# A change to a kernel

A Trainium2 kernel in raw Bass. Each change is traced through the code before it is run; then its result is given, and at the end why.

## The inputs

From the reference program:

~~~python
kernel_name = 'mk_audio_tower_d1_tok_audfeat768_r4_106b0e'
~~~

The reference program's inputs, by name, type and shape:

~~~text
x: float32 [16, 750, 192]
L0_attn_Wq: float32 [192, 192]
L0_attn_bq: float32 [192]
L0_attn_Wk: float32 [192, 192]
L0_attn_bk: float32 [192]
L0_attn_Wv: float32 [192, 192]
L0_attn_bv: float32 [192]
L0_attn_Wp: float32 [192, 192]
L0_attn_bp: float32 [192]
L0_ffn_weights_in: float32 [21, 192]
L0_ffn_weights_out: float32 [21, 192]
~~~

## The kernel

This version passes the check below. Parts that the changes do not touch are left out, as marked.

~~~python
import concourse.bass as bass
from concourse import mybir
from contextlib import ExitStack
def audio_tower_kernel(nc, x, Wq, bq, Wk, bk, Wv, bv, Wp, bp, W_in, W_out, out):
    F32, F32R = mybir.dt.float32, mybir.dt.float32r
    ALU = mybir.AluOpType
    ACT = mybir.ActivationFunctionType
    AX = mybir.AxisListType
    NBATCH, ROWS, D = x.shape
    SEGMENT, DILATION = 128, 2
    SEGTOK = SEGMENT // DILATION
    NTOK = -(-ROWS // SEGMENT) * SEGTOK
    P = 128
    NT = NTOK // P
    LAST = (ROWS - (NT - 1) * P * DILATION + DILATION - 1) // DILATION
    HD = 16
    HEADS = D // HD
    CH = D // 2
    GH = CH // HD
    NODES = W_in.shape[0]
    XD = D + NODES
    LEAVES = 32
    PAIRS = NBATCH // 2
    BANK = 512
    PAD = 256
    SCALE = float(D) ** -0.5
    EPS = 1e-5
    TREE_STEPS = 11
    A0 = 128
    B0 = D - A0
    SETUP_LOADS = 22
    STEPS_AT_END = 5.0
    ctx = ExitStack()
    with ctx:
        def sb(name, shape, dt=F32):
            return ctx.enter_context(nc.sbuf_tensor(name, shape, dt))
        def sem(name):
            return ctx.enter_context(nc.semaphore(name))
        ident = sb("ident", [P, P])
        head_mask = sb("head_mask", [CH, CH])
        w_nat = sb("w_nat", [CH, 3, 2, 2 * A0])
        w_hi = sb("w_hi", [P, 2, 3 * D], F32R)
        w_lo = sb("w_lo", [P, 2, 3 * D], F32R)
        wp_nat = sb("wp_nat", [CH, 2, D])
        wp_ext = sb("wp_ext", [CH, 2, XD])
        w_in = sb("w_in", [NODES, D])
        w_in_sum = sb("w_in_sum", [NODES, 1])
        w_in_mean = sb("w_in_mean", [NODES, 1])
        w_in_c = sb("w_in_c", [NODES, D])
        router = sb("router", [CH, 2, NODES])
        bq_raw = sb("bq_raw", [64, D])
        bq_round = sb("bq_round", [64, D], F32R)
        bq_split = sb("bq_split", [64, D], F32R)
        ones_r = sb("ones_r", [64, P], F32R)
        bk_col = sb("bk_col", [CH, 2])
        bv_col = sb("bv_col", [CH, 2])
        bp_col = sb("bp_col", [CH, 2])
        bp_row = sb("bp_row", [1, XD])
        head_share = sb("head_share", [1, CH])
        bv_diag = sb("bv_diag", [CH, 2, CH])
        m_const = sb("m_const", [CH, 2, XD])
        w_out_raw = sb("w_out_raw", [P, D])
        w_out_round = sb("w_out_round", [P, D], F32R)
        w_out_split = sb("w_out_split", [P, D], F32R)
        minus_half = sb("minus_half", [P, NT])
        x_tok = [sb(f"x_tok{i}", [P, NT, XD + 1]) for i in range(2)]
        x_ch = sb("x_ch", [CH, 2, NT, P + NODES])
        s_max = sb("s_max", [P, NT])
        seg_p = sb("seg_p", [P, NT, SEGTOK])
        seg_pt = sb("seg_pt", [P, NT, P])
# ... lines 71 to 83 left out
        k_sum = sb("k_sum", [CH, 2])
# ... lines 85 to 109 left out
        psum = ctx.enter_context(nc.psum_tensor("psum", [P, 8 * BANK], F32))
        def bank(b, n=1):
            return psum[:, b * BANK:(b + n) * BANK]
        def tiles_in(b, width):
            return bank(b, 2).rearrange("p (t c) -> p t c", c=PAD)[:, 0:NT, 0:width]
# ... lines 115 to 118 left out
        SW = P + NODES
# ... lines 120 to 126 left out
        q_ch_ps = [bank(3 + c) for c in range(2)]
        mix_ps = bank(5)[0:CH, 0:2 * XD].rearrange("p (g c) -> p g c", c=XD)
        out_ps = tiles_in(1, XD)
        const_built, tiles_cleared = sem("const_built"), sem("tiles_cleared")
        weights_loaded, w_transposed, wp_transposed = sem("weights_loaded"), sem("w_transposed"), sem("wp_transposed")
        setup_dve, router_ready = sem("setup_dve"), sem("router_ready")
        router_t_done, wp_router_done, bp_router_done = sem("router_t_done"), sem("wp_router_done"), sem("bp_router_done")
        m_const_done, const_ready = sem("m_const_done"), sem("const_ready")
        x_loaded = [sem("x_loaded0"), sem("x_loaded1")]
        x_ch_done, x_ch_copied = sem("x_ch_done"), sem("x_ch_copied")
        s_done, s_max_done, x_router_copied, s_shifted = sem("s_done"), sem("s_max_done"), sem("x_router_copied"), sem("s_shifted")
        seg_exp_done, seg_pt_done, seg_pt_copied = sem("seg_exp_done"), sem("seg_pt_done"), sem("seg_pt_copied")
# ... lines 139 to 152 left out
        gelu_done, coef_high_done, coef_done = sem("gelu_done"), sem("coef_high_done"), sem("coef_done")
# ... lines 154 to 157 left out
        def wait(eng, semaphore, count):
            if not (isinstance(count, int) and count <= 0):
                eng.wait_ge(semaphore, count)
        def wait_first(eng, semaphore, count):
            eng.wait_ge(semaphore, count)
            eng.nop().then_inc(wait_passed, 1)
        def schedule(eng, slot, looped=PAIRS - 1):
            slot(None, None, (0, 0), None)
            slot(None, (0, 0), (0, 1), None)
            slot((0, 0), (0, 1), (1, 0), None)
            slot((0, 1), (1, 0), (1, 1), None)
            with eng.Fori(1, looped) as j:
                slot((j, 0), (j, 1), (j + 1, 0), j - 1)
                slot((j, 1), (j + 1, 0), (j + 1, 1), None)
            for j in range(looped, PAIRS - 1):
                slot((j, 0), (j, 1), (j + 1, 0), j - 1)
                slot((j, 1), (j + 1, 0), (j + 1, 1), None)
            last = PAIRS - 1
            slot((last, 0), (last, 1), None, last - 1)
            slot((last, 1), None, None, None)
            slot(None, None, None, last)
        def number(batch):
            return 2 * batch[0] + batch[1]
# ... lines 181 to 183 left out
        block = ctx.enter_context(nc.Block())
        @block.sync
        def _(sp):
            for m, w in enumerate((Wq, Wv, Wk)):
                rows = w.rearrange("(h o) i -> o h i", h=2)
                sp.dma_start(w_nat[:, m, :, 0:D], rows).then_inc(weights_loaded, 16)
                sp.dma_start(w_nat[:, m, :, D:2 * A0], rows[:, :, A0:D]).then_inc(weights_loaded, 16)
            sp.dma_start(wp_nat[:, :, :], Wp.rearrange("(h o) i -> o h i", h=2)).then_inc(weights_loaded, 16)
            sp.dma_start(w_in[:, :], W_in).then_inc(weights_loaded, 16)
            for col, b in ((bk_col, bk), (bv_col, bv), (bp_col, bp)):
                sp.dma_start(col[:, :], b.rearrange("(g c) -> c g", g=2),
                             allow_slow_non_contiguous=True).then_inc(weights_loaded, 16)
            sp.dma_start(bp_row[0:1, 0:D], bp.rearrange("(a c) -> a c", a=1)).then_inc(weights_loaded, 16)
            sp.wait_ge(tiles_cleared, 4)
            for part in (0, 32):
                sp.dma_start(bq_raw[part:part + 1, :], bq.rearrange("(a c) -> a c", a=1)).then_inc(weights_loaded, 16)
            first = NODES // 2
            for s in range(4):
                at = s * LEAVES
                sp.dma_start(w_out_raw[at:at + NODES - 1, :], W_out[1:NODES, :]).then_inc(weights_loaded, 16)
                sp.dma_start(w_out_raw[at + NODES - 1:at + NODES - 1 + NODES - first, :],
                             W_out[NODES - 1:NODES, :].to_broadcast([NODES - first, D])).then_inc(weights_loaded, 16)
            def load_x(batch):
                j, p = batch
                rows = x[bass.ds(number(batch), 1), :, :].rearrange("a r c -> (a r) c")
                whole = rows[0:(NT - 1) * P * DILATION, :].rearrange("(t q s) c -> q t s c", q=P, s=DILATION)
                sp.dma_start(x_tok[p][:, 0:NT - 1, 0:D], whole[:, :, 0, :]).then_inc(x_loaded[p], 16)
                rest = rows[(NT - 1) * P * DILATION:ROWS, :].rearrange("(q s) c -> q s c", s=DILATION)
                sp.dma_start(x_tok[p][0:LAST, NT - 1, 0:D], rest[:, 0, :]).then_inc(x_loaded[p], 16)
            load_x((0, 0))
            load_x((0, 1))
            def store(pair):
                sp.wait_ge(result_done, pair + 1)
                dst = out[bass.ds(2 * pair, 2), :, :].rearrange("a (t q) c -> q (a t) c", q=P)
                sp.dma_start(dst, result[:, :, :]).then_inc(stored, 16)
            def slot(b, n, m, pair):
                if n is not None and not (isinstance(n[0], int) and n[0] + 1 >= PAIRS):
                    sp.wait_ge(h_done, number(n) + 1)
                    load_x((n[0] + 1, n[1]))
                if pair is not None:
                    store(pair)
            schedule(sp, slot, looped=PAIRS - 2)
            sp.wait_ge(stored, 16 * PAIRS)
        @block.gpsimd
        def _(pool):
            nc.gpsimd.memset(x_tok[0][:, :, :], 0.0).then_inc(tiles_cleared, 1)
            nc.gpsimd.memset(x_tok[1][:, :, :], 0.0).then_inc(tiles_cleared, 1)
            nc.gpsimd.memset(bq_raw[:, :], 0.0).then_inc(tiles_cleared, 1)
            nc.gpsimd.memset(w_out_raw[:, :], 0.0).then_inc(tiles_cleared, 1)
            nc.gpsimd.memset(ident[:, :], 0.0).then_inc(const_built, 1)
            nc.gpsimd.memset(head_mask[:, :], float(HD) ** -0.5).then_inc(const_built, 1)
            pool.wait_ge(const_built, 2)
            nc.gpsimd.affine_select(out=ident[:, :], in_=ident[:, :], compare_op=ALU.not_equal, fill=1.0,
                                    base=0, pattern=[[-1, P]], channel_multiplier=1).then_inc(const_built, 1)
            heads = head_mask[:, :].rearrange("p (g c) -> p g c", c=HD)
            nc.gpsimd.affine_select(out=heads, in_=heads, compare_op=ALU.is_ge, fill=0.0, base=0,
                                    pattern=[[-HD, GH], [0, HD]], channel_multiplier=1).then_inc(const_built, 1)
            pool.wait_ge(const_built, 4)
            nc.gpsimd.affine_select(out=heads, in_=heads, compare_op=ALU.is_ge, fill=0.0, base=HD - 1,
                                    pattern=[[HD, GH], [0, HD]], channel_multiplier=-1).then_inc(const_built, 1)
            nc.gpsimd.memset(ones_r[:, :].bitcast(F32), 1.0).then_inc(const_built, 1)
            nc.gpsimd.memset(head_share[:, :], 1.0 / HEADS).then_inc(const_built, 1)
            nc.gpsimd.memset(minus_half[:, :], -0.5).then_inc(const_built, 1)
            nc.gpsimd.memset(coef[:, :, :], 0.0).then_inc(const_built, 1)
            nc.gpsimd.memset(seg_pt[:, :, :], 0.0).then_inc(const_built, 1)
            pool.wait_ge(const_built, 10)
            pool.wait_ge(x_loaded[0], 32)
            for i in range(2):
                nc.gpsimd.memset(x_tok[i][:, :, XD:XD + 1], 1.0).then_inc(const_built, 1)
            HALF = NODES // 2
            flat_logits = logits[:, :, :, :].rearrange("p b t n -> p (b t) n")
            def step(pair, k, instruction):
                instruction.then_inc(tree_step, 1)
                wait_first(pool, tree_step, TREE_STEPS * pair + k if isinstance(pair, int) else pair * TREE_STEPS + k)
            def twice(a):
                return a.unsqueeze(3).to_broadcast([P, 2 * NT, a.shape[2], 2])
# ... lines 260 to 282 left out
            def slot(b, n, m, pair):
                if pair is not None:
                    tree_paths(pair)
                if pair is not None:
                    tree_coefficients(pair)
                if n is not None:
                    wait_first(pool, moments1_done, NT * (number(n) + 1))
                    nc.gpsimd.tensor_scalar(var1[:, :], moments1[:, :, 1], EPS, None, ALU.add).then_inc(var1_done, 1)
                    pool.wait_ge(var1_done, number(n) + 1)
                    nc.gpsimd.tensor_tensor(rstd1[:, :], var1[:, :], minus_half[:, :], ALU.pow).then_inc(rstd1_done, 1)
                if pair is not None:
                    split_coefficients(pair)
                if b is not None:
                    pool.wait_ge(q_rsum_done, number(b) + 1)
                    wait(pool, q_ch_done, 2 * number(b))
                    by_head = q_norm[:, :, :].rearrange("p t (h c) -> p t h c", c=HD)
                    nc.gpsimd.tensor_tensor(by_head, q_exp[:, :, :].rearrange("p t (h c) -> p t h c", c=HD),
                                            q_rsum[:, :, :].unsqueeze(3).to_broadcast([P, NT, HEADS, HD]),
                                            ALU.mult).then_inc(q_norm_done, 1)
                if n is not None:
                    pool.wait_ge(y_high_done, number(n) + 1)
                    high = y_split[:, :, 0:D]
                    nc.gpsimd.tensor_tensor(y_split[:, :, D:2 * A0].bitcast(F32R), y[:, :, A0:D],
                                            high[:, :, A0:D], ALU.subtract).then_inc(y_split_done, 1)
                    nc.gpsimd.tensor_tensor(y_split[:, :, 2 * A0:3 * P].bitcast(F32R), y[:, :, 0:A0],
                                            high[:, :, 0:A0], ALU.subtract).then_inc(y_split_done, 1)
                if b is not None:
                    wait_first(pool, moments2_done, NT * (number(b) + 1))
                    nc.gpsimd.tensor_scalar(var2[:, :], moments2[:, :, 1], EPS, None, ALU.add).then_inc(var2_done, 1)
                    pool.wait_ge(var2_done, number(b) + 1)
                    nc.gpsimd.tensor_tensor(rstd2[:, :], var2[:, :], minus_half[:, :], ALU.pow).then_inc(rstd2_done, 1)
                    pool.wait_ge(rstd2_done, number(b) + 1)
                    wait(pool, gelu_done, b[0])
                    nc.gpsimd.tensor_tensor(logits[:, b[1], :, :], h2_ext[:, b[1], :, D:XD],
                                            rstd2[:, :].unsqueeze(2).to_broadcast([P, NT, NODES]),
                                            ALU.mult).then_inc(logits_done, 1)
            schedule(pool, slot)
        @block.scalar
        def _(act):
            def slot(b, n, m, pair):
                if b is not None:
                    for c in range(3):
                        act.wait_ge(yt_done, 3 * number(b) + c + 1)
                        nc.scalar.activation(yt[:, c, :], yt_ps[c][:, 0:NT * P], ACT.Copy).then_inc(yt_copied, 1)
                if m is not None:
                    for c in range(2):
                        act.wait_ge(x_ch_done, 2 * number(m) + c + 1)
                        nc.scalar.activation(x_ch[:, c, :, 0:P],
                                             x_ch_ps[c][0:CH, 0:NT * P].rearrange("p (t c) -> p t c", c=P),
                                             ACT.Copy).then_inc(x_ch_copied, 1)
                if n is not None:
                    act.wait_ge(seg_rz_done, number(n) + 1)
                    for t in range(NT):
                        nc.scalar.activation(h_ext[n[1]][:, t, :], h_ps[:, t, 0:XD], ACT.Copy,
                                             scale=seg_rz[:, t:t + 1]).then_inc(h_copied, 1)
                if pair is not None:
                    act.wait_ge(logits_done, 2 * pair + 2)
                    wait(act, coef_done, pair)
                    nc.scalar.activation(gelu[:, :, :], logits[:, :, :, :].rearrange("p b t n -> p (b t) n"),
                                         ACT.Gelu).then_inc(gelu_done, 1)
                if b is not None:
                    act.wait_ge(k_shift_done, number(b) + 1)
                    for g in range(2):
                        nc.scalar.activation(k_exp[:, g, :], k_ps[g][0:CH, 0:NT * P], ACT.Exp,
# ... lines 347 to 376 left out
        def _(dve):
            steps = [0]
            def step(instruction):
                steps[0] += 1
                instruction.then_inc(setup_dve, 1)
                dve.wait_ge(setup_dve, steps[0])
            dve.wait_ge(weights_loaded, 16 * SETUP_LOADS)
            step(nc.vector.tensor_reduce(w_in_sum[:, :], w_in[:, :], AX.X, ALU.add))
            step(nc.vector.tensor_scalar(w_in_mean[:, :], w_in_sum[:, :], 1.0 / D, None, ALU.mult))
            nc.vector.tensor_scalar(w_in_c[:, :], w_in[:, :], w_in_mean[:, 0:1], None, ALU.subtract).then_inc(router_ready, 1)
            w_ps = bank(0, 3).rearrange("p (m c) -> p m c", c=BANK)[:, :, 0:2 * D].rearrange("p m (a o) -> p a m o", a=2)
            dve.wait_ge(w_transposed, 1)
            for a in range(2):
                nc_hi = w_hi[:, a, :].rearrange("p (m o) -> p m o", m=3)
                step(nc.vector.tensor_copy(nc_hi, w_ps[:, a]))
                step(nc.vector.tensor_tensor(w_lo[:, a, :].rearrange("p (m o) -> p m o", m=3), w_ps[:, a],
                                             nc_hi.bitcast(F32), ALU.subtract))
            dve.wait_ge(wp_transposed, 1)
            step(nc.vector.tensor_copy(wp_ext[:, :, 0:D], bank(3)[0:CH, 0:2 * D].rearrange("p (g c) -> p g c", g=2)))
            step(nc.vector.tensor_copy(bq_round[:, :], bq_raw[:, :]))
            step(nc.vector.tensor_copy(bq_split[0:32, :], bq_round[0:32, :].bitcast(F32)))
            step(nc.vector.tensor_tensor(bq_split[32:64, :], bq_raw[32:64, :], bq_round[32:64, :].bitcast(F32), ALU.subtract))
            step(nc.vector.tensor_copy(w_out_round[:, :], w_out_raw[:, :]))
            step(nc.vector.tensor_copy(w_out_split[0:64, :], w_out_round[0:64, :].bitcast(F32)))
            step(nc.vector.tensor_tensor(w_out_split[64:P, :], w_out_raw[64:P, :], w_out_round[64:P, :].bitcast(F32), ALU.subtract))
            dve.wait_ge(router_t_done, 1)
            router_ps = bank(4)[0:CH, 0:2 * NODES].rearrange("p (g n) -> p g n", g=2)
            nc.vector.tensor_copy(router[:, :, :], router_ps).then_inc(router_ready, 1)
            step(nc.vector.tensor_copy(x_ch[:, :, :, P:P + NODES],
                                       router_ps.unsqueeze(2).to_broadcast([CH, 2, NT, NODES])))
            dve.wait_ge(wp_router_done, 1)
            step(nc.vector.tensor_copy(wp_ext[:, :, D:XD], bank(5)[0:CH, 0:2 * NODES].rearrange("p (g n) -> p g n", g=2)))
            dve.wait_ge(bp_router_done, 1)
            step(nc.vector.tensor_copy(bp_row[0:1, D:XD], bank(6)[0:1, 0:NODES]))
            for g in range(2):
                step(nc.vector.tensor_scalar(bv_diag[:, g, :], head_mask[:, :], bv_col[:, g:g + 1], None, ALU.mult))
            nc.vector.tensor_copy(k_sum[:, :], bk_col[:, :]).then_inc(router_ready, 1)
            dve.wait_ge(m_const_done, 1)
            step(nc.vector.tensor_copy(m_const[:, :, :], bank(7)[0:CH, 0:2 * XD].rearrange("p (g c) -> p g c", g=2)))
            nc.vector.nop().then_inc(const_ready, 1)
            def by_head(a):
                return a.rearrange("p t (h c) -> p t h c", c=HD)
            def seg_half(s):
                return slice(s * SEGTOK, (s + 1) * SEGTOK)
            def moments(source, stats, stats_done, result_, result_done_, count):
                for t in range(NT):
                    nc.vector.bn_stats(stats[:, t, :], source[:, t, 0:D]).then_inc(stats_done, 1)
                wait_first(dve, stats_done, NT * count)
                for t in range(NT):
                    nc.vector.bn_aggr(result_[:, t, :], stats[:, t, :]).then_inc(result_done_, 1)
            def slot(b, n, m, pair):
# ... lines 428 to 477 left out
                if m is not None:
# ... lines 479 to 484 left out
                    for s in range(2):
                        h = seg_half(s)
                        nc.vector.tensor_tensor(seg_p[h, :, :], s_ps[h, :, h],
                                                s_max[h, :].unsqueeze(2).to_broadcast([SEGTOK, NT, SEGTOK]),
                                                ALU.subtract).then_inc(s_shifted, 1)
                if m is not None:
                    dve.wait_ge(seg_pt_done, nm + 1)
                    dve.wait_ge(x_router_copied, nm + 1)
                    for s in range(2):
                        h = seg_half(s)
                        nc.vector.tensor_copy(seg_pt[h, :, h], seg_pt_ps[:, :, h]).then_inc(seg_pt_copied, 1)
                if pair is not None:
                    dve.wait_ge(ffn_done, pair + 1)
# ... lines 498 to 500 left out
                if b is not None:
                    dve.wait_ge(out_done, NT * (nb + 1))
                    wait(dve, logits_done, nb - 1)
                    wait(dve, result_done, b[0])
                    nc.vector.tensor_tensor(h2_ext[:, b[1], :, :], out_ps, h_ext[b[1]][:, :, :], ALU.add).then_inc(h2_done, 1)
                    dve.wait_ge(h2_done, nb + 1)
                    moments(h2_ext[:, b[1]], stats2, stats2_done, moments2, moments2_done, nb + 1)
            schedule(dve, slot)
        @block.tensor
        def _(pe):
            pe.wait_ge(weights_loaded, 16 * SETUP_LOADS)
            pe.wait_ge(const_built, 12)
            for m in range(3):
                for a in range(2):
                    for h in range(2):
                        at = a * D + h * CH
                        last = nc.tensor.transpose(bank(m)[:, at:at + CH], w_nat[:, m, h, a * A0:(a + 1) * A0], ident[0:CH, 0:CH])
            last.then_inc(w_transposed, 1)
            for e in range(2):
                for h in range(2):
                    at = e * D + h * CH
                    last = nc.tensor.transpose(bank(3)[0:CH, at:at + CH], wp_nat[:, h, e * CH:(e + 1) * CH], ident[0:CH, 0:CH])
            last.then_inc(wp_transposed, 1)
            pe.wait_ge(router_ready, 1)
            for g in range(2):
                last = nc.tensor.transpose(bank(4)[0:CH, g * NODES:(g + 1) * NODES], w_in_c[:, g * CH:(g + 1) * CH],
                                           ident[0:NODES, 0:NODES])
            last.then_inc(router_t_done, 1)
            pe.wait_ge(router_ready, 2)
            for e in range(2):
                for h in range(2):
                    last = nc.tensor.matmul(bank(5)[0:CH, e * NODES:(e + 1) * NODES], wp_nat[:, h, e * CH:(e + 1) * CH],
                                            router[:, h, :], start=(h == 0), stop=(h == 1))
            last.then_inc(wp_router_done, 1)
            for h in range(2):
                last = nc.tensor.matmul(bank(6)[0:1, 0:NODES], bp_col[:, h:h + 1], router[:, h, :], start=(h == 0), stop=(h == 1))
            last.then_inc(bp_router_done, 1)
            pe.wait_ge(router_ready, 3)
            for g in range(2):
                o = bank(7)[0:CH, g * XD:(g + 1) * XD]
                nc.tensor.matmul(o, bv_diag[:, g, :], wp_ext[:, g, :], start=True, stop=False)
                last = nc.tensor.matmul(o, head_share[0:1, :], bp_row[0:1, :], start=False, stop=True)
            last.then_inc(m_const_done, 1)
            pe.wait_ge(const_ready, 1)
            HIGH_A, B_CHUNK, LOW_A = range(3)
            passes = [(HIGH_A, w_hi, 0), (HIGH_A, w_lo, 0), (LOW_A, w_hi, 0), (B_CHUNK, w_hi, 1), (B_CHUNK, w_lo, 1)]
            def transposes(out_, tiles, width):
                for t, tile in enumerate(tiles):
                    last_ = nc.tensor.transpose(out_[0:width, t * P:(t + 1) * P], tile, ident[:, :])
                return last_
            def slot(b, n, m, pair):
# ... lines 552 to 560 left out
                def queries_and_values(t):
                    for i, (c, w, a) in enumerate(passes):
                        last_ = nc.tensor.matmul(qv_ps[:, t, 0:2 * D], yt[:, c, t * P:(t + 1) * P], w[:, a, 0:2 * D],
                                                 start=(i == 0), stop=(i == len(passes) - 1))
                        if i == 0:
                            nc.tensor.matmul(qv_ps[:, t, 0:D], ones_r[:, :], bq_split[:, :],
                                             start=False, stop=False, skip_group_check=True)
                    last_.then_inc(qv_done, 1)
                def scores(t):
                    for c in range(2):
                        last_ = nc.tensor.matmul(s_ps[:, t, :], x_ch[:, c, t, 0:P], x_ch[:, c, t, :],
                                                 start=(c == 0), stop=(c == 1))
                    last_.then_inc(s_done, 1)
                def query_transposes(g):
                    transposes(q_ch_ps[g], [q_norm[:, t, g * CH:(g + 1) * CH] for t in range(NT)], CH).then_inc(q_ch_done, 1)
                def mixed(t):
                    for g in range(2):
                        last_ = nc.tensor.matmul(out_ps[:, t, :], q_ch[:, g, t * P:(t + 1) * P], mix[:, g, :],
                                                 start=(g == 0), stop=(g == 1))
                    last_.then_inc(out_done, 1)
                if b is not None:
                    pe.wait_ge(y_split_done, 2 * (nb + 1))
                    for c in range(3):
                        if c == 2 and b[1] == 1:
                            wait(pe, result_done, b[0])
                        transposes(yt_ps[c], [y_split[:, t, c * P:(c + 1) * P] for t in range(NT)], P).then_inc(yt_done, 1)
                if m is not None:
                    pe.wait_ge(x_loaded[m[1]], 32 * (m[0] + 1))
                    for c in range(2):
                        transposes(x_ch_ps[c], [x_tok[m[1]][:, t, c * CH:(c + 1) * CH] for t in range(NT)], CH).then_inc(x_ch_done, 1)
                if n is not None:
                    pe.wait_ge(seg_pt_copied, 2 * (nn + 1))
                    wait(pe, h2_done, nn - 1)
                    for t in range(NT):
                        last_ = nc.tensor.matmul(h_ps[:, t, :], seg_pt[:, t, :], x_tok[n[1]][:, t, :], start=True, stop=True)
                    last_.then_inc(h_done, 1)
                if b is not None:
                    pe.wait_ge(yt_copied, 3 * (nb + 1))
                    keys(0)
                    keys(1)
                    if m is not None:
                        pe.wait_ge(x_ch_copied, 2 * (nm + 1))
                    for t in range(NT):
                        queries_and_values(t)
                if m is not None:
                    pe.wait_ge(x_ch_copied, 2 * (nm + 1))
                    if pair is not None:
                        scores(0)
                if b is not None:
                    pe.wait_ge(k_exp_done, 2 * (nb + 1))
                    for t in range(NT):
                        for g in range(2):
# ... lines 613 to 642 left out
                if b is not None:
                    pe.wait_ge(q_ch_copied, 2 * (nb + 1))
                    pe.wait_ge(mix_ready, 2 * (nb + 1))
                    if n is not None:
                        pe.wait_ge(h_copied, NT * (nn + 1))
                    mixed(0)
                    mixed(1)
                if m is not None:
                    wait_first(pe, seg_exp_done, nm + 1)
                    for t in range(NT):
                        last_ = nc.tensor.transpose(seg_pt_ps[:, t, :], seg_p[:, t, :], ident[:, :])
                    last_.then_inc(seg_pt_done, 1)
                if pair is not None:
                    pe.wait_ge(coef_t_copied, 2 * pair + 2)
                    if b is not None:
                        pe.wait_ge(mix_ready, 2 * (nb + 1))
                    for t in range(2 * NT):
                        last_ = nc.tensor.matmul(ffn_ps[:, t, :], coef_t[:, t // NT, t % NT * P:(t % NT + 1) * P], w_out_split[:, :],
                                                 start=True, stop=True)
                    last_.then_inc(ffn_done, 1)
                if b is not None:
                    mixed(2)
            schedule(pe, slot)
    return nc
_INS = ["x", "L0_attn_Wq", "L0_attn_bq", "L0_attn_Wk", "L0_attn_bk", "L0_attn_Wv", "L0_attn_bv", "L0_attn_Wp",
        "L0_attn_bp", "L0_ffn_weights_in", "L0_ffn_weights_out"]
def kernel(**inputs):
# ... lines 670 to 675 left out
    for name in _INS:
        a = _np.ascontiguousarray(inputs[name])
        arrays[f"in_{name}_dram"] = a
        args.append(nc.dram_tensor(f"in_{name}_dram", a.shape, _mybir.dt.from_np(a.dtype), kind="ExternalInput").ap())
    batches, rows, width = inputs["x"].shape
    tokens = -(-rows // 128) * 64
    args.append(nc.dram_tensor("out_0_dram", (batches, tokens, width), _mybir.dt.float32, kind="ExternalOutput").ap())
# ... lines 683 to 686 left out
~~~

## The check

Each version is built for the chip and then run in the instruction-level simulator with its race detector on. The run must end, and the outputs must be finite and agree with the reference within bounds. A version can fail by a data race, a semaphore race, a deadlock, NaN or inf, wrong values, a read of memory that it has not written, or a refusal by the build. The simulator fills memory that was never written with NaN and refuses most reads of bytes that still belong to an earlier tile.

## Change 1, to the kernel above

~~~diff
--- before.py
+++ after.py
@@ -28,7 +28,7 @@
     TREE_STEPS = 11
     A0 = 128
     B0 = D - A0
-    SETUP_LOADS = 22
+    CONSTANTS = 11
     STEPS_AT_END = 5.0
     ctx = ExitStack()
     with ctx:
@@ -127,11 +127,19 @@
         q_ch_ps = [bank(3 + c) for c in range(2)]
         mix_ps = bank(5)[0:CH, 0:2 * XD].rearrange("p (g c) -> p g c", c=XD)
         out_ps = tiles_in(1, XD)
-        const_built, tiles_cleared = sem("const_built"), sem("tiles_cleared")
-        weights_loaded, w_transposed, wp_transposed = sem("weights_loaded"), sem("w_transposed"), sem("wp_transposed")
-        setup_dve, router_ready = sem("setup_dve"), sem("router_ready")
-        router_t_done, wp_router_done, bp_router_done = sem("router_t_done"), sem("wp_router_done"), sem("bp_router_done")
-        m_const_done, const_ready = sem("m_const_done"), sem("const_ready")
+        w_ps = bank(3, 3).rearrange("p (m c) -> p m c", c=BANK)[:, :, 0:2 * D].rearrange("p m (a o) -> p a m o", a=2)
+        wp_ps = bank(2)[0:CH, 0:2 * D].rearrange("p (g c) -> p g c", g=2)
+        router_ps = bank(0)[0:CH, 0:2 * NODES].rearrange("p (g n) -> p g n", g=2)
+        wp_router_ps = bank(1)[0:CH, 0:2 * NODES].rearrange("p (g n) -> p g n", g=2)
+        bp_router_ps = bank(1)[0:1, 2 * NODES:3 * NODES]
+        m_const_ps = bank(3)[0:CH, 0:2 * XD].rearrange("p (g c) -> p g c", g=2)
+        ident_built, const_built, tiles_cleared = sem("ident_built"), sem("const_built"), sem("tiles_cleared")
+        w_in_loaded, w_loaded, wp_loaded = sem("w_in_loaded"), sem("w_loaded"), sem("wp_loaded")
+        biases_loaded, w_out_loaded = sem("biases_loaded"), sem("w_out_loaded")
+        w_transposed, wp_transposed, router_transposed = sem("w_transposed"), sem("wp_transposed"), sem("router_transposed")
+        w_in_centred, router_ready, w_high_done = sem("w_in_centred"), sem("router_ready"), sem("w_high_done")
+        wp_router_done, setup_dve = sem("wp_router_done"), sem("setup_dve")
+        wp_ready, m_const_done, const_ready = sem("wp_ready"), sem("m_const_done"), sem("const_ready")
         x_loaded = [sem("x_loaded0"), sem("x_loaded1")]
         x_ch_done, x_ch_copied = sem("x_ch_done"), sem("x_ch_copied")
         s_done, s_max_done, x_router_copied, s_shifted = sem("s_done"), sem("s_max_done"), sem("x_router_copied"), sem("s_shifted")
@@ -166,7 +174,9 @@
             slot(None, (0, 0), (0, 1), None)
             slot((0, 0), (0, 1), (1, 0), None)
             slot((0, 1), (1, 0), (1, 1), None)
-            with eng.Fori(1, looped) as j:
+            slot((1, 0), (1, 1), (2, 0), 0)
+            slot((1, 1), (2, 0), (2, 1), None)
+            with eng.Fori(2, looped) as j:
                 slot((j, 0), (j, 1), (j + 1, 0), j - 1)
                 slot((j, 1), (j + 1, 0), (j + 1, 1), None)
             for j in range(looped, PAIRS - 1):
@@ -184,25 +194,6 @@
         block = ctx.enter_context(nc.Block())
         @block.sync
         def _(sp):
-            for m, w in enumerate((Wq, Wv, Wk)):
-                rows = w.rearrange("(h o) i -> o h i", h=2)
-                sp.dma_start(w_nat[:, m, :, 0:D], rows).then_inc(weights_loaded, 16)
-                sp.dma_start(w_nat[:, m, :, D:2 * A0], rows[:, :, A0:D]).then_inc(weights_loaded, 16)
-            sp.dma_start(wp_nat[:, :, :], Wp.rearrange("(h o) i -> o h i", h=2)).then_inc(weights_loaded, 16)
-            sp.dma_start(w_in[:, :], W_in).then_inc(weights_loaded, 16)
-            for col, b in ((bk_col, bk), (bv_col, bv), (bp_col, bp)):
-                sp.dma_start(col[:, :], b.rearrange("(g c) -> c g", g=2),
-                             allow_slow_non_contiguous=True).then_inc(weights_loaded, 16)
-            sp.dma_start(bp_row[0:1, 0:D], bp.rearrange("(a c) -> a c", a=1)).then_inc(weights_loaded, 16)
-            sp.wait_ge(tiles_cleared, 4)
-            for part in (0, 32):
-                sp.dma_start(bq_raw[part:part + 1, :], bq.rearrange("(a c) -> a c", a=1)).then_inc(weights_loaded, 16)
-            first = NODES // 2
-            for s in range(4):
-                at = s * LEAVES
-                sp.dma_start(w_out_raw[at:at + NODES - 1, :], W_out[1:NODES, :]).then_inc(weights_loaded, 16)
-                sp.dma_start(w_out_raw[at + NODES - 1:at + NODES - 1 + NODES - first, :],
-                             W_out[NODES - 1:NODES, :].to_broadcast([NODES - first, D])).then_inc(weights_loaded, 16)
             def load_x(batch):
                 j, p = batch
                 rows = x[bass.ds(number(batch), 1), :, :].rearrange("a r c -> (a r) c")
@@ -210,8 +201,24 @@
                 sp.dma_start(x_tok[p][:, 0:NT - 1, 0:D], whole[:, :, 0, :]).then_inc(x_loaded[p], 16)
                 rest = rows[(NT - 1) * P * DILATION:ROWS, :].rearrange("(q s) c -> q s c", s=DILATION)
                 sp.dma_start(x_tok[p][0:LAST, NT - 1, 0:D], rest[:, 0, :]).then_inc(x_loaded[p], 16)
+            sp.dma_start(w_in[:, :], W_in).then_inc(w_in_loaded, 16)
+            sp.wait_ge(tiles_cleared, 2)
             load_x((0, 0))
+            sp.dma_start(wp_nat[:, :, :], Wp.rearrange("(h o) i -> o h i", h=2)).then_inc(wp_loaded, 16)
+            for col, b in ((bp_col, bp), (bv_col, bv), (bk_col, bk)):
+                sp.dma_start(col[:, :], b.rearrange("(g c) -> c g", g=2),
+                             allow_slow_non_contiguous=True).then_inc(biases_loaded, 16)
+            sp.dma_start(bp_row[0:1, 0:D], bp.rearrange("(a c) -> a c", a=1)).then_inc(biases_loaded, 16)
             load_x((0, 1))
+            sp.wait_ge(tiles_cleared, 4)
+            for part in (0, 32):
+                sp.dma_start(bq_raw[part:part + 1, :], bq.rearrange("(a c) -> a c", a=1)).then_inc(biases_loaded, 16)
+            first = NODES // 2
+            for s in range(4):
+                at = s * LEAVES
+                sp.dma_start(w_out_raw[at:at + NODES - 1, :], W_out[1:NODES, :]).then_inc(w_out_loaded, 16)
+                sp.dma_start(w_out_raw[at + NODES - 1:at + NODES - 1 + NODES - first, :],
+                             W_out[NODES - 1:NODES, :].to_broadcast([NODES - first, D])).then_inc(w_out_loaded, 16)
             def store(pair):
                 sp.wait_ge(result_done, pair + 1)
                 dst = out[bass.ds(2 * pair, 2), :, :].rearrange("a (t q) c -> q (a t) c", q=P)
@@ -226,30 +233,29 @@
             sp.wait_ge(stored, 16 * PAIRS)
         @block.gpsimd
         def _(pool):
-            nc.gpsimd.memset(x_tok[0][:, :, :], 0.0).then_inc(tiles_cleared, 1)
-            nc.gpsimd.memset(x_tok[1][:, :, :], 0.0).then_inc(tiles_cleared, 1)
-            nc.gpsimd.memset(bq_raw[:, :], 0.0).then_inc(tiles_cleared, 1)
-            nc.gpsimd.memset(w_out_raw[:, :], 0.0).then_inc(tiles_cleared, 1)
+            for i in range(2):
+                nc.gpsimd.memset(x_tok[i][:, NT - 1, 0:D], 0.0).then_inc(tiles_cleared, 1)
             nc.gpsimd.memset(ident[:, :], 0.0).then_inc(const_built, 1)
             nc.gpsimd.memset(head_mask[:, :], float(HD) ** -0.5).then_inc(const_built, 1)
             pool.wait_ge(const_built, 2)
             nc.gpsimd.affine_select(out=ident[:, :], in_=ident[:, :], compare_op=ALU.not_equal, fill=1.0,
-                                    base=0, pattern=[[-1, P]], channel_multiplier=1).then_inc(const_built, 1)
+                                    base=0, pattern=[[-1, P]], channel_multiplier=1).then_inc(ident_built, 1)
+            nc.gpsimd.memset(bq_raw[:, :], 0.0).then_inc(tiles_cleared, 1)
+            nc.gpsimd.memset(w_out_raw[:, :], 0.0).then_inc(tiles_cleared, 1)
             heads = head_mask[:, :].rearrange("p (g c) -> p g c", c=HD)
             nc.gpsimd.affine_select(out=heads, in_=heads, compare_op=ALU.is_ge, fill=0.0, base=0,
                                     pattern=[[-HD, GH], [0, HD]], channel_multiplier=1).then_inc(const_built, 1)
-            pool.wait_ge(const_built, 4)
+            pool.wait_ge(const_built, 3)
             nc.gpsimd.affine_select(out=heads, in_=heads, compare_op=ALU.is_ge, fill=0.0, base=HD - 1,
                                     pattern=[[HD, GH], [0, HD]], channel_multiplier=-1).then_inc(const_built, 1)
+            nc.gpsimd.memset(seg_pt[:, :, :], 0.0).then_inc(const_built, 1)
+            for i in range(2):
+                nc.gpsimd.memset(x_tok[i][:, :, XD:XD + 1], 1.0).then_inc(const_built, 1)
             nc.gpsimd.memset(ones_r[:, :].bitcast(F32), 1.0).then_inc(const_built, 1)
             nc.gpsimd.memset(head_share[:, :], 1.0 / HEADS).then_inc(const_built, 1)
             nc.gpsimd.memset(minus_half[:, :], -0.5).then_inc(const_built, 1)
             nc.gpsimd.memset(coef[:, :, :], 0.0).then_inc(const_built, 1)
-            nc.gpsimd.memset(seg_pt[:, :, :], 0.0).then_inc(const_built, 1)
-            pool.wait_ge(const_built, 10)
-            pool.wait_ge(x_loaded[0], 32)
-            for i in range(2):
-                nc.gpsimd.memset(x_tok[i][:, :, XD:XD + 1], 1.0).then_inc(const_built, 1)
+            pool.wait_ge(const_built, CONSTANTS)
             HALF = NODES // 2
             flat_logits = logits[:, :, :, :].rearrange("p b t n -> p (b t) n")
             def step(pair, k, instruction):
@@ -319,6 +325,10 @@
             schedule(pool, slot)
         @block.scalar
         def _(act):
+            for i, w in enumerate((Wq, Wv, Wk)):
+                rows = w.rearrange("(h o) i -> o h i", h=2)
+                act.dma_start(w_nat[:, i, :, 0:D], rows).then_inc(w_loaded, 16)
+                act.dma_start(w_nat[:, i, :, D:2 * A0], rows[:, :, A0:D]).then_inc(w_loaded, 16)
             def slot(b, n, m, pair):
                 if b is not None:
                     for c in range(3):
@@ -330,6 +340,11 @@
                         nc.scalar.activation(x_ch[:, c, :, 0:P],
                                              x_ch_ps[c][0:CH, 0:NT * P].rearrange("p (t c) -> p t c", c=P),
                                              ACT.Copy).then_inc(x_ch_copied, 1)
+                if n is None and m is not None:
+                    act.wait_ge(w_transposed, 1)
+                    for a in range(2):
+                        nc.scalar.activation(w_hi[:, a, :].rearrange("p (m o) -> p m o", m=3), w_ps[:, a],
+                                             ACT.Copy).then_inc(w_high_done, 1)
                 if n is not None:
                     act.wait_ge(seg_rz_done, number(n) + 1)
                     for t in range(NT):
@@ -337,7 +352,6 @@
                                              scale=seg_rz[:, t:t + 1]).then_inc(h_copied, 1)
                 if pair is not None:
                     act.wait_ge(logits_done, 2 * pair + 2)
-                    wait(act, coef_done, pair)
                     nc.scalar.activation(gelu[:, :, :], logits[:, :, :, :].rearrange("p b t n -> p (b t) n"),
                                          ACT.Gelu).then_inc(gelu_done, 1)
                 if b is not None:
@@ -380,40 +394,42 @@
                 steps[0] += 1
                 instruction.then_inc(setup_dve, 1)
                 dve.wait_ge(setup_dve, steps[0])
-            dve.wait_ge(weights_loaded, 16 * SETUP_LOADS)
+            dve.wait_ge(w_in_loaded, 16)
             step(nc.vector.tensor_reduce(w_in_sum[:, :], w_in[:, :], AX.X, ALU.add))
             step(nc.vector.tensor_scalar(w_in_mean[:, :], w_in_sum[:, :], 1.0 / D, None, ALU.mult))
-            nc.vector.tensor_scalar(w_in_c[:, :], w_in[:, :], w_in_mean[:, 0:1], None, ALU.subtract).then_inc(router_ready, 1)
-            w_ps = bank(0, 3).rearrange("p (m c) -> p m c", c=BANK)[:, :, 0:2 * D].rearrange("p m (a o) -> p a m o", a=2)
-            dve.wait_ge(w_transposed, 1)
-            for a in range(2):
-                nc_hi = w_hi[:, a, :].rearrange("p (m o) -> p m o", m=3)
-                step(nc.vector.tensor_copy(nc_hi, w_ps[:, a]))
-                step(nc.vector.tensor_tensor(w_lo[:, a, :].rearrange("p (m o) -> p m o", m=3), w_ps[:, a],
-                                             nc_hi.bitcast(F32), ALU.subtract))
-            dve.wait_ge(wp_transposed, 1)
-            step(nc.vector.tensor_copy(wp_ext[:, :, 0:D], bank(3)[0:CH, 0:2 * D].rearrange("p (g c) -> p g c", g=2)))
-            step(nc.vector.tensor_copy(bq_round[:, :], bq_raw[:, :]))
-            step(nc.vector.tensor_copy(bq_split[0:32, :], bq_round[0:32, :].bitcast(F32)))
-            step(nc.vector.tensor_tensor(bq_split[32:64, :], bq_raw[32:64, :], bq_round[32:64, :].bitcast(F32), ALU.subtract))
-            step(nc.vector.tensor_copy(w_out_round[:, :], w_out_raw[:, :]))
-            step(nc.vector.tensor_copy(w_out_split[0:64, :], w_out_round[0:64, :].bitcast(F32)))
-            step(nc.vector.tensor_tensor(w_out_split[64:P, :], w_out_raw[64:P, :], w_out_round[64:P, :].bitcast(F32), ALU.subtract))
-            dve.wait_ge(router_t_done, 1)
-            router_ps = bank(4)[0:CH, 0:2 * NODES].rearrange("p (g n) -> p g n", g=2)
+            nc.vector.tensor_scalar(w_in_c[:, :], w_in[:, :], w_in_mean[:, 0:1], None, ALU.subtract).then_inc(w_in_centred, 1)
+            dve.wait_ge(router_transposed, 1)
+            nc.vector.tensor_copy(x_ch[:, :, :, P:P + NODES],
+                                  router_ps.unsqueeze(2).to_broadcast([CH, 2, NT, NODES])).then_inc(router_ready, 1)
             nc.vector.tensor_copy(router[:, :, :], router_ps).then_inc(router_ready, 1)
-            step(nc.vector.tensor_copy(x_ch[:, :, :, P:P + NODES],
-                                       router_ps.unsqueeze(2).to_broadcast([CH, 2, NT, NODES])))
-            dve.wait_ge(wp_router_done, 1)
-            step(nc.vector.tensor_copy(wp_ext[:, :, D:XD], bank(5)[0:CH, 0:2 * NODES].rearrange("p (g n) -> p g n", g=2)))
-            dve.wait_ge(bp_router_done, 1)
-            step(nc.vector.tensor_copy(bp_row[0:1, D:XD], bank(6)[0:1, 0:NODES]))
-            for g in range(2):
-                step(nc.vector.tensor_scalar(bv_diag[:, g, :], head_mask[:, :], bv_col[:, g:g + 1], None, ALU.mult))
-            nc.vector.tensor_copy(k_sum[:, :], bk_col[:, :]).then_inc(router_ready, 1)
-            dve.wait_ge(m_const_done, 1)
-            step(nc.vector.tensor_copy(m_const[:, :, :], bank(7)[0:CH, 0:2 * XD].rearrange("p (g c) -> p g c", g=2)))
-            nc.vector.nop().then_inc(const_ready, 1)
+            def split_weights():
+                for a in range(2):
+                    dve.wait_ge(w_high_done, 2)
+                    step(nc.vector.tensor_tensor(w_lo[:, a, :].rearrange("p (m o) -> p m o", m=3), w_ps[:, a],
+                                                 w_hi[:, a, :].bitcast(F32).rearrange("p (m o) -> p m o", m=3), ALU.subtract))
+            def extend_projection():
+                dve.wait_ge(wp_transposed, 1)
+                step(nc.vector.tensor_copy(wp_ext[:, :, 0:D], wp_ps))
+                dve.wait_ge(wp_router_done, 1)
+                step(nc.vector.tensor_copy(wp_ext[:, :, D:XD], wp_router_ps))
+                dve.wait_ge(biases_loaded, 16 * 6)
+                step(nc.vector.tensor_copy(bp_row[0:1, D:XD], bp_router_ps))
+                dve.wait_ge(const_built, CONSTANTS)
+                for g in range(2):
+                    step(nc.vector.tensor_scalar(bv_diag[:, g, :], head_mask[:, :], bv_col[:, g:g + 1], None, ALU.mult))
+                nc.vector.nop().then_inc(wp_ready, 1)
+            def finish_constants():
+                step(nc.vector.tensor_copy(bq_round[:, :], bq_raw[:, :]))
+                step(nc.vector.tensor_copy(bq_split[0:32, :], bq_round[0:32, :].bitcast(F32)))
+                step(nc.vector.tensor_tensor(bq_split[32:64, :], bq_raw[32:64, :], bq_round[32:64, :].bitcast(F32), ALU.subtract))
+                dve.wait_ge(m_const_done, 1)
+                step(nc.vector.tensor_copy(m_const[:, :, :], m_const_ps))
+                nc.vector.nop().then_inc(const_ready, 1)
+                dve.wait_ge(w_out_loaded, 16 * 8)
+                step(nc.vector.tensor_copy(w_out_round[:, :], w_out_raw[:, :]))
+                step(nc.vector.tensor_copy(w_out_split[0:64, :], w_out_round[0:64, :].bitcast(F32)))
+                step(nc.vector.tensor_tensor(w_out_split[64:P, :], w_out_raw[64:P, :], w_out_round[64:P, :].bitcast(F32), ALU.subtract))
+                nc.vector.nop().then_inc(const_ready, 1)
             def by_head(a):
                 return a.rearrange("p t (h c) -> p t h c", c=HD)
             def seg_half(s):
@@ -487,6 +503,8 @@
                         nc.vector.tensor_tensor(seg_p[h, :, :], s_ps[h, :, h],
                                                 s_max[h, :].unsqueeze(2).to_broadcast([SEGTOK, NT, SEGTOK]),
                                                 ALU.subtract).then_inc(s_shifted, 1)
+                if n is None and m is not None:
+                    split_weights()
                 if m is not None:
                     dve.wait_ge(seg_pt_done, nm + 1)
                     dve.wait_ge(x_router_copied, nm + 1)
@@ -505,43 +523,48 @@
                     nc.vector.tensor_tensor(h2_ext[:, b[1], :, :], out_ps, h_ext[b[1]][:, :, :], ALU.add).then_inc(h2_done, 1)
                     dve.wait_ge(h2_done, nb + 1)
                     moments(h2_ext[:, b[1]], stats2, stats2_done, moments2, moments2_done, nb + 1)
+                if n is None and m is not None:
+                    extend_projection()
+                if b is None and n is not None:
+                    finish_constants()
             schedule(dve, slot)
         @block.tensor
         def _(pe):
-            pe.wait_ge(weights_loaded, 16 * SETUP_LOADS)
-            pe.wait_ge(const_built, 12)
-            for m in range(3):
-                for a in range(2):
+            pe.wait_ge(ident_built, 1)
+            pe.wait_ge(w_in_centred, 1)
+            for g in range(2):
+                last = nc.tensor.transpose(router_ps[:, g, :], w_in_c[:, g * CH:(g + 1) * CH], ident[0:NODES, 0:NODES])
+            last.then_inc(router_transposed, 1)
+            def transpose_weights():
+                pe.wait_ge(w_loaded, 16 * 6)
+                for i in range(3):
+                    for a in range(2):
+                        for h in range(2):
+                            last_ = nc.tensor.transpose(w_ps[:, a, i, h * CH:(h + 1) * CH],
+                                                        w_nat[:, i, h, a * A0:(a + 1) * A0], ident[0:CH, 0:CH])
+                last_.then_inc(w_transposed, 1)
+            def project_router():
+                pe.wait_ge(wp_loaded, 16)
+                for e in range(2):
                     for h in range(2):
-                        at = a * D + h * CH
-                        last = nc.tensor.transpose(bank(m)[:, at:at + CH], w_nat[:, m, h, a * A0:(a + 1) * A0], ident[0:CH, 0:CH])
-            last.then_inc(w_transposed, 1)
-            for e in range(2):
+                        last_ = nc.tensor.transpose(wp_ps[:, e, h * CH:(h + 1) * CH], wp_nat[:, h, e * CH:(e + 1) * CH],
+                                                    ident[0:CH, 0:CH])
+                last_.then_inc(wp_transposed, 1)
+                pe.wait_ge(biases_loaded, 16 * 6)
+                pe.wait_ge(router_ready, 2)
+                for e in range(2):
+                    for h in range(2):
+                        nc.tensor.matmul(wp_router_ps[:, e, :], wp_nat[:, h, e * CH:(e + 1) * CH],
+                                         router[:, h, :], start=(h == 0), stop=(h == 1))
                 for h in range(2):
-                    at = e * D + h * CH
-                    last = nc.tensor.transpose(bank(3)[0:CH, at:at + CH], wp_nat[:, h, e * CH:(e + 1) * CH], ident[0:CH, 0:CH])
-            last.then_inc(wp_transposed, 1)
-            pe.wait_ge(router_ready, 1)
-            for g in range(2):
-                last = nc.tensor.transpose(bank(4)[0:CH, g * NODES:(g + 1) * NODES], w_in_c[:, g * CH:(g + 1) * CH],
-                                           ident[0:NODES, 0:NODES])
-            last.then_inc(router_t_done, 1)
-            pe.wait_ge(router_ready, 2)
-            for e in range(2):
-                for h in range(2):
-                    last = nc.tensor.matmul(bank(5)[0:CH, e * NODES:(e + 1) * NODES], wp_nat[:, h, e * CH:(e + 1) * CH],
-                                            router[:, h, :], start=(h == 0), stop=(h == 1))
-            last.then_inc(wp_router_done, 1)
-            for h in range(2):
-                last = nc.tensor.matmul(bank(6)[0:1, 0:NODES], bp_col[:, h:h + 1], router[:, h, :], start=(h == 0), stop=(h == 1))
-            last.then_inc(bp_router_done, 1)
-            pe.wait_ge(router_ready, 3)
-            for g in range(2):
-                o = bank(7)[0:CH, g * XD:(g + 1) * XD]
-                nc.tensor.matmul(o, bv_diag[:, g, :], wp_ext[:, g, :], start=True, stop=False)
-                last = nc.tensor.matmul(o, head_share[0:1, :], bp_row[0:1, :], start=False, stop=True)
-            last.then_inc(m_const_done, 1)
-            pe.wait_ge(const_ready, 1)
+                    last_ = nc.tensor.matmul(bp_router_ps, bp_col[:, h:h + 1], router[:, h, :], start=(h == 0), stop=(h == 1))
+                last_.then_inc(wp_router_done, 1)
+            def mix_biases():
+                pe.wait_ge(wp_ready, 1)
+                for g in range(2):
+                    nc.tensor.matmul(m_const_ps[:, g, :], bv_diag[:, g, :], wp_ext[:, g, :], start=True, stop=False)
+                    last_ = nc.tensor.matmul(m_const_ps[:, g, :], head_share[0:1, :], bp_row[0:1, :], start=False, stop=True)
+                last_.then_inc(m_const_done, 1)
             HIGH_A, B_CHUNK, LOW_A = range(3)
             passes = [(HIGH_A, w_hi, 0), (HIGH_A, w_lo, 0), (LOW_A, w_hi, 0), (B_CHUNK, w_hi, 1), (B_CHUNK, w_lo, 1)]
             def transposes(out_, tiles, width):
@@ -580,6 +603,8 @@
                     last_.then_inc(out_done, 1)
                 if b is not None:
                     pe.wait_ge(y_split_done, 2 * (nb + 1))
+                    if isinstance(b[0], int) and nb == 0:
+                        pe.wait_ge(const_ready, 1)
                     for c in range(3):
                         if c == 2 and b[1] == 1:
                             wait(pe, result_done, b[0])
@@ -588,7 +613,12 @@
                     pe.wait_ge(x_loaded[m[1]], 32 * (m[0] + 1))
                     for c in range(2):
                         transposes(x_ch_ps[c], [x_tok[m[1]][:, t, c * CH:(c + 1) * CH] for t in range(NT)], CH).then_inc(x_ch_done, 1)
+                if n is None and m is not None:
+                    transpose_weights()
                 if n is not None:
+                    if b is None:
+                        pe.wait_ge(const_built, CONSTANTS)
+                        pe.wait_ge(wp_ready, 1)
                     pe.wait_ge(seg_pt_copied, 2 * (nn + 1))
                     wait(pe, h2_done, nn - 1)
                     for t in range(NT):
@@ -603,6 +633,8 @@
                     for t in range(NT):
                         queries_and_values(t)
                 if m is not None:
+                    if n is None:
+                        pe.wait_ge(router_ready, 2)
                     pe.wait_ge(x_ch_copied, 2 * (nm + 1))
                     if pair is not None:
                         scores(0)
@@ -647,6 +679,10 @@
                         pe.wait_ge(h_copied, NT * (nn + 1))
                     mixed(0)
                     mixed(1)
+                if n is None and m is not None:
+                    project_router()
+                if b is None and n is not None:
+                    mix_biases()
                 if m is not None:
                     wait_first(pe, seg_exp_done, nm + 1)
                     for t in range(NT):
@@ -654,6 +690,8 @@
                     last_.then_inc(seg_pt_done, 1)
                 if pair is not None:
                     pe.wait_ge(coef_t_copied, 2 * pair + 2)
+                    if isinstance(pair, int) and pair == 0:
+                        pe.wait_ge(const_ready, 2)
                     if b is not None:
                         pe.wait_ge(mix_ready, 2 * (nb + 1))
                     for t in range(2 * NT):
~~~

### Trace

1. Hunks in order.
 - Constants: `SETUP_LOADS` becomes `CONSTANTS = 11`.
 - PSUM views: `w_ps` banks 3-5, `wp_ps` bank 2, `router_ps` bank 0, `wp_router_ps`/`bp_router_ps` bank 1, `m_const_ps` bank 3. Setup semaphores are split.
 - `schedule`: pair 1 is peeled and `Fori` starts at 2.
 - SP: the six W loads leave, x loads come early, waits are on `tiles_cleared` 2 and 4.
 - Pool: smaller x_tok clears, new `ident_built`, `seg_pt` memset moved, `wait_ge(const_built, CONSTANTS)`.
 - ACT: issues the W loads, copies `w_hi`, and drops the gelu wait on `coef_done`.
 - DVE: short setup; `split_weights`, `extend_projection` and `finish_constants` move into slots; the `k_sum` copy is removed.
 - PE: short setup; `transpose_weights`, `project_router` and `mix_biases` move into slots, with extra waits.

2. Pool counts. `const_built`: ident 1, head_mask 2, wait 2, first head affine_select 3, wait 3, second 4, `seg_pt` 5, two x_tok columns 7, ones_r 8, head_share 9, minus_half 10, coef 11. This matches `CONSTANTS`. `tiles_cleared`: two x_tok clears, then bq_raw and w_out_raw, makes 4. SP waits 2 before the x loads and 4 before the bq and W_out loads. The counts close.

3. Load counts. `w_in_loaded` 16; `w_loaded` six loads, wait 96; `wp_loaded` 16; `biases_loaded` three columns, bp_row and two bq rows make six, wait `16 * 6`; `w_out_loaded` eight, wait `16 * 8`. All waits take the full total.

4. x_tok: columns D:XD are no longer cleared. Who writes them before the h matmul? The name `x_router_copied` indicates the copy, whose line is left out; DVE waits it before `seg_pt_copied`, and PE waits `seg_pt_copied` before reading the full tile. Column XD is covered by PE's `if b is None: pe.wait_ge(const_built, CONSTANTS)`. The x DMA writes 0:D only, disjoint from column XD. Rows beyond LAST in tile NT-1 are cleared before `load_x`. No fault on printed lines.

5. First slot, `slot(None, None, (0, 0), None)`, for deadlock.
 - PE: x_ch transposes, `transpose_weights`, wait router_ready 2, wait x_ch_copied 2, scores, `project_router`, wait seg_exp_done, seg_pt transposes.
 - ACT: x_ch copies, then `w_hi` after w_transposed, later the segment exp.
 - DVE: s_max, s_shifted, `split_weights`, wait seg_pt_done, copy to seg_pt, `extend_projection`.
 `project_router` needs wp_loaded, biases_loaded 96 and router_ready 2, none of which depends on DVE after this point. No cycle.
 Second slot: PE waits wp_ready, given by `extend_projection`; `mix_biases` precedes the seg_pt transposes; `finish_constants` at DVE's slot end then gets m_const_done. Third slot: PE waits const_ready 1. No cycle on printed lines.

6. PSUM reuse. Does `m_const_ps` in bank 3 overwrite `w_ps` before DVE reads it? `mix_biases` waits wp_ready, incremented after both `split_weights` steps and after ACT's `w_high_done` 2. Closed. Bank 1: the bp group's start clears bits only, and the wp_router groups are already complete; their data stays, by the Trainium skill's PSUM page. The banks of x_ch_ps and s_ps are in left-out lines and cannot be judged.

7. `seg_pt` ordering. The old PE waited `const_built` 12 before any work, so every seg_pt_done came after the memset. Now the writers are:
 - Pool: `nc.gpsimd.memset(seg_pt[:, :, :], 0.0).then_inc(const_built, 1)`, increment number 5.
 - DVE, first slot: `nc.vector.tensor_copy(seg_pt[h, :, h], seg_pt_ps[:, :, h])`, after `seg_pt_done` 1 and `x_router_copied` 1.
 What orders DVE behind the memset?

8. Following each chain back.
 - seg_pt_done comes from PE, whose waits up to there are ident_built 1, w_in_centred, x_loaded, w_loaded, router_ready, x_ch_copied, wp_loaded, biases_loaded 96 and seg_exp_done.
 - ident_built precedes the memset in Pool's program.
 - x_loaded depends on tiles_cleared 2, biases_loaded on tiles_cleared 4; the fourth is the w_out_raw memset, also before the seg_pt memset.
 - seg_exp_done needs s_shifted on DVE, itself from scores.
 - `split_weights` waits w_high_done, from ACT behind w_transposed.
 None reaches const_built 5. PE's `wait_ge(const_built, CONSTANTS)` is in the second slot. DVE's is in `extend_projection`, called at the end of the first slot, after the copy.

9. Could Pool join through x_router_copied? Pool's printed slot has no `m` branch, and its left-out helpers belong to pairs and coefficients. It enters `schedule` only after const_built 11, but nothing on the first copy's path is shown to come from Pool's schedule. Both instructions write the diagonal blocks of seg_pt, so a late memset would zero the attention weights. Pool and DVE are separate streams; the Trainium skill says they synchronise only through semaphores. The pair is unordered.

10. Remaining places. The ACT gelu wait: for pair p it still waits logits_done 2p+2. Pool issues tree_coefficients(p-1) in slot b=(p,0), before the logits of (p,1), with stepped waits, so tree reads of old gelu come first; split_coefficients is left out. minus_half and coef are on Pool behind CONSTANTS; ones_r and head_share are on PE behind CONSTANTS; head_mask and bv_diag are behind DVE's CONSTANTS wait. `k_sum` loses its setup copy; its use is left out. The peeled schedule keeps the sequence 0, 1, then 2 onwards. W_out is covered by const_ready 2 before the first ffn matmul.

11. Ranking: the seg_pt write-write pair, Pool memset against the DVE copy in the first slot, lacks an ordering path whatever the timing, and comes before any later risk. The k_sum removal and hidden PSUM bank assignments are only possible faults. In time the memset probably lands earlier, so values might be right, but a race detector based on ordering should report it. The forecast is a data race on seg_pt.

Verdict before the run: it fails with a data race (chance of passing: 14 in 100).

### Result

The version failed with a data race.

~~~text
RaceCondition: Single-core race (core 0)
WRITE(seg_pt) without proper synchronization with prior op WRITE(seg_pt) which is Pool instruction #15, but this WRITE is only synchronized with Pool instructions through #12.
Prior Instruction I-169 :  PL Memset out=[dt.float32@seg_pt_set:[[384, 128], [1, 384]]] mode=Const constant=0  update:S[const_built]++1
Current Instruction I-952 : DVE TensorCopy wait:S[x_router_copied]>=1 out=[dt.float32@seg_pt_set:[[384, 64], [128, 3], [1, 64]]] in=[dt.float32@psum_set:[[4096, 64], [128, 3], [1, 64]]]  update:S[seg_pt_copied]++1
~~~

## Trying a fix

Steps 7 to 9 already found this fault: the prior write I-169 is the `seg_pt` memset, Pool #15, and I-952 is the first-slot DVE copy, covered through #12 only. The copy needs DVE's full `const_built` wait ahead of it; the existing one in `extend_projection` comes too late.

~~~diff
--- before.py
+++ after.py
@@ -506,4 +506,5 @@
                 if n is None and m is not None:
                     split_weights()
+                    dve.wait_ge(const_built, CONSTANTS)
                 if m is not None:
                     dve.wait_ge(seg_pt_done, nm + 1)
~~~

DVE now passes `const_built` 11 before its first copy into `seg_pt`, so the memset, increment 5, is ordered ahead of this and every later copy. Pool reaches 11 waiting only on its own counts 2 and 3, so no cycle arises. The x_tok, ones_r and head_mask uses already have full waits. Remaining risks are the removed `k_sum` copy and PSUM banks reused on left-out lines, which this race may have hidden; a pass is likely. Chance of passing: 77 in 100.

The patched version passed the check.

The run confirms that a `const_built` wait ahead of the first-slot copy cures the fault; the patched version was not run on a chip. The wait takes all eleven increments where the memset is the fifth, so it also orders that copy behind Pool's six later memsets, which this fault does not require. The later wait in `extend_projection` is now redundant and could go. The pass found no fault from the `k_sum` removal or the left-out PSUM banks.

## Why change 1 failed

The deciding rule, from the message and the Trainium skill's account of independent engines, is that two engines' writes to the same bytes need a semaphore path. In the base kernel PE's `pe.wait_ge(const_built, 12)` preceded every `seg_pt_done`, which protected the copy. A chip is exposed too: a memset that lands after the copy would zero copied weights (not run).

The trace in hindsight. Steps 7 to 9 decided it, and they hold. The doubts on left-out lines, `k_sum` and the banks of `x_ch_ps` and `s_ps` (steps 6, 10 and 11), are not settled by the failure. The patched version leaves those lines unchanged and passes, so they raise no complaint in the simulator. Step 9 rested partly on unseen Pool helpers; the message's sync point, before the memset, supports its conclusion.

To carry over. When one setup-wide wait is split into local waits, trace for each cleared or constant tile a path of semaphores and program order from the clearing instruction to the first later writer, as well as to the first reader, on each other engine or DMA queue that touches the same bytes. A wait placed later in the same stream does not cover an earlier write.
